# A change to a kernel

A Trainium2 kernel in Tile. Each change is traced through the code before it is run; then its result is given, and at the end why.

## The inputs

From the reference program:

~~~python
kernel_name = 'mk_gnn_preln_d1_gnn_r8_06bf6d'
_drawn_inputs = setup_inputs
def setup_inputs(seed: int=0):
    np.random.seed(seed)
    _w = jnp.asarray
    def _rec_inputs():
        import jax
        import jax.numpy as jnp
        _gk = jax.random.key(seed)
        x = -0.0003713 + 1 * jax.random.normal(jax.random.fold_in(_gk, 1), (12500, 256), jnp.float32)
        _s = jax.random.randint(jax.random.fold_in(_gk, 2), (100000,), 0, 12500, jnp.int32)
        _d = jax.random.randint(jax.random.fold_in(_gk, 3), (100000,), 0, 12500, jnp.int32)
        _loop = jnp.arange(12500, dtype=jnp.int32)
        src = jnp.concatenate([_s, _d, _loop])
        dst = jnp.concatenate([_d, _s, _loop])
        _o = jnp.argsort(dst, stable=True)
        src = src[_o]
        dst = dst[_o]
        edge_type_8 = jax.random.randint(jax.random.fold_in(_gk, 12), (212500,), 0, 8, jnp.int32)
        return (x, src, dst, edge_type_8)
    x, src, dst, edge_type_8 = _rec_inputs()
    def _L0_gnn_setup():
        import jax, jax.numpy as jnp
        import numpy as np
        N_NODES = 6250
        N_EDGES = 100000
        IN_FEAT = 256
        OUT_FEAT = 256
        NUM_RELS = 8
        ALPHA = 0.5
        key = jax.random.key(seed)
        k1, k2, k3, k4, k5, k6 = jax.random.split(key, 6)
        x = jax.random.normal(k1, (N_NODES, IN_FEAT), dtype=jnp.float32)
        edge_index = jax.random.randint(k2, (2, N_EDGES), 0, N_NODES, dtype=jnp.int64)
        edge_type = jax.random.randint(k3, (N_EDGES,), 0, NUM_RELS, dtype=jnp.int64)
        gain = float(np.sqrt(2.0))
        lim_w = gain * float(np.sqrt(6.0 / (IN_FEAT + OUT_FEAT)))
        weight = jax.random.uniform(k4, (NUM_RELS, IN_FEAT, OUT_FEAT), dtype=jnp.float32, minval=-lim_w, maxval=lim_w)
        loop_weight = jax.random.uniform(k5, (IN_FEAT, OUT_FEAT), dtype=jnp.float32, minval=-lim_w, maxval=lim_w)
        h_bias = jnp.zeros((OUT_FEAT,), dtype=jnp.float32)
        return {'edge_index': edge_index, 'x': x, 'edge_type': edge_type, 'weight': weight, 'h_bias': h_bias, 'loop_weight': loop_weight}
    _L0_gnn_all = _L0_gnn_setup()
    _L0_gnn_in = {k: v for k, v in _L0_gnn_all.items() if k in ('weight', 'h_bias', 'loop_weight')}
    del _L0_gnn_all
    return {'x': x, 'src': src, 'dst': dst, 'edge_type_8': edge_type_8, 'L0_gnn_weight': _L0_gnn_in['weight'], 'L0_gnn_h_bias': _L0_gnn_in['h_bias'], 'L0_gnn_loop_weight': _L0_gnn_in['loop_weight']}
def setup_inputs(seed=0):
    import zlib
    import numpy as np
    out = dict(_drawn_inputs(seed))
    spreads = {'L0_gnn_h_bias': (0.0, 0.31)}
    factors = {}
    for name, (base, spread) in spreads.items():
        noise = np.random.default_rng([zlib.crc32(name.encode()), seed]).standard_normal(out[name].shape)
        drawn = base * np.exp(spread * noise) if base else spread * noise
        out[name] = jnp.asarray(drawn.astype(out[name].dtype))
    for name, factor in factors.items():
        out[name] = (out[name] * factor).astype(out[name].dtype)
    return out
~~~

## The kernel

This version passes the check below. Parts that the changes do not touch are left out, as marked.

~~~python
import dataclasses
from contextlib import ExitStack
import concourse.bass as bass
import concourse.tile as tile
from concourse import mybir
from concourse.masks import make_identity, make_lower_triangular
from concourse._compat import with_exitstack
F32 = mybir.dt.float32
BF16 = mybir.dt.bfloat16
U8 = mybir.dt.uint8
I32 = mybir.dt.int32
AF = mybir.ActivationFunctionType
ALU = mybir.AluOpType
AX = mybir.AxisListType
PSUM = bass.MemoryType.PSUM
DRAM = bass.MemoryType.DRAM
SYNC_DEP = mybir.DependencyInfo(mybir.DependencyClass.Sync, mybir.DependencyReason.DATA)
DVE = mybir.EngineType.DVE
SP = mybir.EngineType.SP
ACT = mybir.EngineType.Activation
P = 128
EPS = 1e-5
# ... lines 23 to 29 stand in the diff
SHIFT = 7
LASTS = 22
PLACES = 32
TURNS = 256
NEAR = 8
WIN = 22
TAPER = 1
REACH = ((0, 13), (5, 17))
GROUP = 128
SLOTS = 6
CLEARED = 3
RING = GROUP * SLOTS
# ... lines 42 to 49 left out
CLOSE = 8
# ... lines 51 to 63 left out
PAIR = 2
# ... lines 65 to 70 left out
BATCH = 4
# ... lines 72 to 81 left out
ROOM = 5
SHARE = 1.15
OVERDUE = 24
REGS = 16
class Plan:
    def __init__(self, N, E):
        U = PAIR * P
        first = RAW * U
        self.parts = []
        if E > first:
            size = int((P * U - SPARE) * E / (E - N))
# ... lines 93 to 99 stand in the diff
        self.NT = NU * PAIR - (1 if self.EU <= P else 0)
        a = size / P if E > first else EDGES
        self.rate = N / E * a
# ... lines 103 to 109 stand in the diff
        self.starts = [0, *range(rest, N, GROUP)] if rest else list(range(0, N, GROUP))
        self.ends = self.starts[1:] + [N]
        self.NG = len(self.starts)
        self.last = [
            min([NU - 1, *(int((e + 2 - b) / a) + 1 for a, b in self.low)]) for e in self.ends]
        self.last[-1] = NU - 1
        self.first = [
            max(0, min(int((s - WIN - 2 - b) / a) for a, b in self.high) - 1) if s else 0
            for s in self.starts]
        self.blocks = [
            [k for k in range(1, NB)
# ... lines 121 to 128 stand in the diff
    E = src.shape[0]
    KC = D // P
    R = w.shape[2] // D
    with tc.tile_pool(name="gd", bufs=1, space=DRAM) as gd, \
            tc.tile_pool(name="gc", bufs=1) as gc, \
            tc.tile_pool(name="gs", bufs=1) as gs, \
            tc.tile_pool(name="gp", bufs=1, space=PSUM) as gp:
        hx = gd.tile([N * R, D], F32, name="hx")
        acc = gd.tile([N + P, D], F32, name="gacc")
        before = gc.tile([P, P], F32, name="before")
        make_lower_triangular(nc, before, val=1.0, diag=False)
        spare = gc.tile([P, 1], F32, name="spare")
        nc.gpsimd.iota(spare, pattern=[[0, 1]], base=N, channel_multiplier=1,
# ... lines 142 to 145 left out
        def at(a, start, n):
            return a[start : start + n] if isinstance(start, int) else a[bass.ds(start, n)]
        def nodes(d0, n):
            hr = gs.tile([P, D], F32, name="g_hr")
            nc.sync.dma_start(hr[:n], at(h32, d0, n))
            xr = gs.tile([P, D], F32, name="g_xr")
            nc.sync.dma_start(xr[:n], at(x, d0, n))
# ... lines 153 to 162 left out
            nc.sync.dma_start(at(acc, d0, n), xr[:n])
# ... lines 164 to 171 left out
            nc.sync.dma_start(
                at(hx.rearrange("(n r) d -> n r d", r=R), d0, n), hs[:n])
        def edges(e0, n):
            column = [[1, n], [1, 1]]
            c = {}
            for name, a in (("s", src), ("d", dst), ("t", etype)):
                i = gs.tile([P, 1], I32, name=f"g_{name}")
                nc.sync.dma_start(i[:n], at(a, e0, n).rearrange("(p q) -> p q", q=1))
# ... lines 180 to 182 left out
            nc.sync.dma_start(row[:n, :n], at(dst, e0, n).unsqueeze(0).to_broadcast([n, n]))
# ... lines 184 to 191 left out
            nc.vector.tensor_sub(away[:n], spare[:n], c["d"][:n])
# ... lines 193 to 209 left out
        for body, total in ((nodes, N), (edges, E)):
# ... lines 211 to 215 left out
        nc.sync.dma_start(out, acc[:N])
# ... lines 217 to 228 left out
):
    nc = tc.nc
    N, D = x.shape
    E = src.shape[0]
    R = weight.shape[0]
# ... lines 234 to 236 left out
    assert all(o + n <= WIN for o, n in REACH)
    assert KC * R * WIN <= 512
    plan = Plan(N, E)
    NT = plan.NT
    U = PAIR * P
    NU = plan.NU
    EU = plan.EU
    NB = plan.NB
    TB, SB = (R - 1).bit_length(), SHIFT
    assert R == 1 << TB and N << (TB + SB) < 1 << 24
    assert RAW <= P and RAW % REGS == 0 and WIDE - U < 1 << SB and BEFORE + EDGES < WIDE and PAIR * BEFORE <= WIDE - U
# ... lines 248 to 250 left out
    h32 = dram.tile([N, D], F32, name="h32")
    h32_bytes = h32.bitcast(U8).rearrange("n d -> (n d)").unsqueeze(0)
    const = ctx.enter_context(tc.tile_pool(name="const", bufs=1))
# ... lines 254 to 258 left out
    low = const.tile([P, NB], F32, name="low")
    high = const.tile([P, NB], F32, name="high")
    counts = const.tile([P, NB], F32, name="counts")
    line = const.tile([P, XG * GROUP], F32, name="line")
# ... lines 263 to 268 left out
    own = const.tile([P, 2], F32, name="own")
# ... lines 270 to 272 left out
    NK = -(-(N + plan.skew) // RING)
    wraps = const.tile([P, NK], F32, name="wraps")
    def row_of(u):
        return (0, u) if u < RAW else (1 + (u - RAW) // P, (u - RAW) % P)
    NARROWED = max(0, (row_of(NU - 1)[1] + 1 - TAPER) // PAIR * PAIR)
# ... lines 278 to 285 left out
    with ExitStack() as main:
# ... lines 287 to 292 left out
        small = main.enter_context(tc.tile_pool(name="small", bufs=4))
# ... lines 294 to 296 left out
        marks = main.enter_context(tc.tile_pool(name="marks", bufs=1))
        selves = main.enter_context(tc.tile_pool(name="selves", bufs=SLOTS + 1))
        types = main.enter_context(tc.tile_pool(name="types", bufs=2))
        ps_e = main.enter_context(tc.tile_pool(name="ps_e", bufs=1, space=PSUM))
        banks = [ps_e.tile([P, 512], F32, name=f"ps{i}") for i in range(BANKS)]
        ps_c = main.enter_context(tc.tile_pool(name="ps_c", bufs=1, space=PSUM))
        fixed = ps_c.tile([P, 512], F32, name="fixed")
        iota_f = fixed[:, :C]
        packed = fixed[:, C : C + WIDE].bitcast(I32)
        assert C + WIDE <= 512
        ps_d = main.enter_context(tc.tile_pool(name="ps_d", bufs=1, space=PSUM))
        pt = ps_d.tile([P, 512], F32, name="pt")
        ps_o = main.enter_context(tc.tile_pool(name="ps_o", bufs=1, space=PSUM))
        outs = [ps_o.tile([P, 2, D], F32, name=f"po{i}") for i in range(2)]
        msg, oh, offsets, kind = {}, {}, {}, {}
        firsts, stops, loops, marked, typed, gidx, col = {}, {}, {}, {}, {}, {}, {}
        added, zeroed, listed, finished = {}, {}, set(), set()
        single, fetches, stores = {}, {SP: [], ACT: []}, []
        counters = [tc.alloc_semaphore(f"rows{i}") for i in range(COUNTERS)]
        fetched, summed = {}, {}
        landings = [tc.alloc_semaphore(f"landed{i}") for i in range(LANDINGS)]
        landed = {}
        state = {"h32": None}
        runs = {}
        def in_run(kind, i, last):
            name, count = runs.get(kind, (None, 0))
            key = f"{kind}{count}"
            if last:
                if name is not None:
                    tc.declare_fence(i.ins, group=key)
                runs[kind] = (None, count + 1)
# ... lines 328 to 335 left out
        def fill_in(b):
            nat = filled_in[b] = natural()
            nat["spans"] = small.tile([P, 2], I32, name="spans")
            if b == NB - 1:
                rows_ = plan.parts[b - 1][2]
                for name in "std":
                    nc.vector.memset(nat[name][(rows_ - 1) // 64 * 64 :], N if name == "d" else 0)
                nc.vector.memset(nat["spans"][:, 1:2], N)
        def load_indices(b):
# ... lines 345 to 347 left out
            if b == 0:
                for name, a in (("s", src), ("d", dst), ("t", etype)):
                    nc.sync.dma_start(nat[name][:, :U], bass.AP(
                        tensor=a.tensor, offset=a.offset, ap=[[U, P], [1, U]]))
                return nat
            start, stop, rows_ = plan.parts[b - 1]
            half = rows_ // 2
            tail = b == NB - 1
            back = stop - (rows_ - half) * EDGES - BEFORE
            for name, a, more in (("s", src, 0), ("d", dst, 1), ("t", etype, 0)):
                for r, n, begin in ((0, half, start - BEFORE), (half, rows_ - half - tail, back)):
                    nc.sync.dma_start(nat[name][r : r + n, : WIDE + more], bass.AP(
                        tensor=a.tensor, offset=a.offset + begin, ap=[[EDGES, n], [1, WIDE + more]]))
                if tail:
                    begin = stop - EDGES - BEFORE
                    nc.sync.dma_start(
                        nat[name][rows_ - 1 : rows_, : E - begin],
                        a[begin:E].rearrange("(p q) -> p q", p=1))
# ... lines 366 to 370 left out
        def turned(got, cols, to):
# ... lines 372 to 376 left out
            return [lambda: shared(
                turn, [(2, lambda: nc.vector.tensor_copy(to(), pt[:, :U]))], wait=SETTLE)]
        def work_tile(got, name, tag, dtype=F32):
            got[name] = ep.tile(
                [P, U if tag == 3 else WIDE], dtype, tag=f"work{tag}", name=name)
            return got[name]
        def core(got, name):
            return got[name][:, BEFORE : BEFORE + EDGES]
# ... lines 385 to 390 left out
        def compacted(got, bit, bits, n):
            def step(k):
# ... lines 393 to 397 left out
            return [lambda k=k: step(k) for k in range(bits)]
        def sources(b, got):
            if b == 0:
                def copy():
                    nc.vector.tensor_copy(work_tile(got, "sf", 2)[:, :U], got["s"][:, :U])
                return [copy, *turned(
                    got, "sf", lambda: gidx.setdefault(b, idx.tile([P, U], I32, name="gidx")))]
# ... lines 405 to 407 left out
            def layout():
                start, stop, n = plan.parts[b - 1]
# ... lines 410 to 413 left out
                nc.vector.tensor_scalar(
                    steps[:, v], rank, float(EDGES - U), float(-BEFORE), op0=ALU.mult, op1=ALU.add)
                nc.vector.scalar_tensor_tensor(
                    steps[:, v], later[:, v], float((U - EDGES) * n), steps[:, v],
                    op0=ALU.mult, op1=ALU.add)
                nc.vector.tensor_scalar(
                    own[:, v], rank, float(half - 1), float(stop - start - n * EDGES),
                    op0=ALU.is_equal, op1=ALU.mult)
                nc.vector.tensor_scalar(own[:, v], own[:, v], float(EDGES), None, op0=ALU.add)
                if n < P:
                    beyond = small.tile([P, 1], F32, name="beyond")
                    nc.vector.tensor_scalar(
                        beyond, rank, float(n), float(-EDGES - 1), op0=ALU.is_ge, op1=ALU.mult)
                    nc.vector.tensor_tensor(own[:, v], own[:, v], beyond, op=ALU.add)
            def spans():
                start, stop, n = plan.parts[b - 1]
# ... lines 430 to 438 left out
                nc.vector.tensor_scalar(
                    got["again"], apart, float(n * U - (stop - start)), middle[:, v],
# ... lines 441 to 457 left out
            def unpacks():
                nc.vector.tensor_single_scalar(
                    work_tile(got, "from", 5, I32)[:, :U], packed[:, :U], TB + SB,
                    op=ALU.logical_shift_right)
                nc.vector.tensor_scalar(
                    work_tile(got, "sf", 2)[:, :U], got["from"][:, :U], 0.0, float(N - 1),
                    op0=ALU.max, op1=ALU.min)
                nc.vector.tensor_single_scalar(
                    work_tile(got, "rest", 3, I32)[:, :U], packed[:, :U], (1 << (TB + SB)) - 1,
# ... lines 467 to 469 left out
            return [rises, *([layout] if fresh else []), spans, stays, shifts, codes, packs, *compacted(got, TB, SB, WIDE), unpacks,
                    *turned(got, "sf", lambda: gidx.setdefault(b, idx.tile([P, U], I32, name="gidx"))),
                    *kept_sources(b, got)]
        def last_edges(b, got):
            if b == 0:
                return []
            def selves_():
                nc.vector.tensor_tensor(
                    work_tile(got, "same", 5)[:, :EDGES], core(got, "s"), core(got, "d"),
                    op=ALU.is_equal)
            def ends():
                nc.vector.scalar_tensor_tensor(
                    work_tile(got, "end", 2)[:, :EDGES], core(got, "rise"), 1.0, got["same"][:, :EDGES],
                    op0=ALU.is_equal, op1=ALU.mult)
            def ours():
                got["ends"] = small.tile([P, 1], F32, name="number")
# ... lines 486 to 501 left out
                stops[b] = small.tile([P, 1], F32, name="ends")
                nc.vector.tensor_tensor(stops[b], firsts[b], got["ends"], op=ALU.add)
# ... lines 504 to 512 left out
            def begins():
                at = work_tile(got, "at", 0, I32)[:, :LASTS]
# ... lines 515 to 524 left out
        def columns(b, got):
# ... lines 526 to 528 left out
            def bases():
                if b == 0:
                    got["first"] = got["d"][:, 0:1]
                else:
# ... lines 533 to 535 left out
                    got["first"] = small.tile([P, 1], F32, name="first")
                    nc.vector.tensor_tensor(got["first"], up, got["from_"], op=ALU.add)
                got["base"] = small.tile([P, 1], F32, name="base")
                nc.vector.tensor_scalar(
                    got["base"], got["first"], low[:, b : b + 1], high[:, b : b + 1],
                    op0=ALU.max, op1=ALU.min)
            def plain():
                nc.vector.tensor_scalar(
                    work_tile(got, "col", 2)[:, :U], got["d"][:, :U], got["base"], None,
# ... lines 545 to 555 left out
            def plain_typed():
                nc.vector.scalar_tensor_tensor(
                    got["col"][:, :U], got["col"][:, :U], float(R), got["t"][:, :U],
# ... lines 559 to 564 left out
            def plain_sum():
                nc.vector.memset(counts[:, b : b + 1], 0.0)
                nc.vector.tensor_reduce(
                    counts[:RAW, b : b + 1], got["there"][:RAW, :U], AX.X, ALU.add)
            def offs():
                off = small.tile([P, 1], F32, name="off")
                nc.vector.tensor_tensor(off, got["from_"], got["base"], op=ALU.subtract)
                got["add"] = small.tile([P, PAIR], F32, name="add")
                for i, (_, o, _) in enumerate(halves):
# ... lines 574 to 577 left out
            def fits():
                fit = got["fit"] = small.tile([P, 1], F32, name="fit")
                nc.vector.scalar_tensor_tensor(
                    core(got, "stay"), line[:, :EDGES], got["own"], core(got, "stay"),
                    op0=ALU.is_lt, op1=ALU.mult, accum_out=fit)
                nc.vector.tensor_scalar(
                    fit, fit, got["ends"], got["own"], op0=ALU.add, op1=ALU.is_equal)
                far = small.tile([P, 4], F32, name="far")
                checks = [(got["again"], 0, U)]
                nc.vector.tensor_tensor(far[:, 0:1], got["first"], got["base"], op=ALU.subtract)
# ... lines 588 to 591 left out
                checks += [(far[:, i : i + 1], least, greatest) for i, least, greatest in (
                    (0, 0, WIN), (1, -NEAR, WIN), (2, 0, WIDE - U), (3, 0, WIDE - U))]
# ... lines 594 to 598 left out
            def there():
                nc.vector.tensor_scalar(
                    work_tile(got, "there", 1)[:, :U], line[:, :U], got["again"], None, op0=ALU.is_ge)
            def moved():
                work_tile(got, "col", 2)
                for i, (h, _, _) in enumerate(halves):
                    nc.vector.tensor_scalar(
                        got["col"][:, h], got["rest"][:, h], got["add"][:, i : i + 1], 0.0,
                        op0=ALU.add, op1=ALU.max)
            def to():
                for i, (h, _, n) in enumerate(halves):
# ... lines 610 to 614 left out
            def final():
                nc.vector.tensor_tensor(
                    got["col"][:, :U], got["col"][:, :U], got["there"][:, :U], op=ALU.mult)
            def valid():
                got["valid"] = small.tile([P, 1], F32, name="valid")
                nc.vector.scalar_tensor_tensor(
                    got["there"][:, :U], got["col"][:, :U], 0.0, got["there"][:, :U],
                    op0=ALU.is_gt, op1=ALU.mult, accum_out=got["valid"])
            def all_():
                nc.vector.scalar_tensor_tensor(
                    got["valid"], got["ends"], float(LASTS), got["valid"], op0=ALU.min, op1=ALU.add)
                nc.vector.tensor_tensor(
                    counts[:, b : b + 1], got["valid"], got["fit"], op=ALU.mult)
            if b == 0:
                return [
                    *kept_sources(b, got), bases, plain, plain_from, plain_to, plain_typed, plain_final, plain_sum, *turned(
                        got, "col", lambda: col.setdefault(b, cols.tile([P, U], F32, name="cols")))]
            return [bases, offs, fits, there, moved, to, final, valid, all_,
                    *turned(got, "col", lambda: col.setdefault(b, cols.tile([P, U], F32, name="cols")))]
# ... lines 634 to 653 left out
        def verdict(got):
# ... lines 655 to 659 left out
            def differs():
                nc.vector.tensor_scalar(flag, pt[0:1, 0:1], float(E), None, op0=ALU.not_equal)
# ... lines 662 to 666 left out
        done = {"norm": 0, "weights": False, "late": [], "tile": None, "free": 0, "step": False}
        def shared(first, then, ready=lambda: True, wait=0):
            if done["tile"] is None:
                first()
# ... lines 671 to 673 left out
            jobs.append((first, list(then), ready, done["tile"] + wait, done["step"]))
        def advance(t):
            if active:
                at, f, _ = active[0]
                if t is None and writes:
                    writes.pop(0)[2]()
                elif (t is None or at <= t) and not writes:
                    active.pop(0)
                    f()
                    if not active:
                        done["free"] = done["tile"] + ROOM
                return
            for k, (first, then, ready, at, of_step) in enumerate(jobs):
                if ready() and (t is None or max(at, done["free"]) <= t):
                    jobs.pop(k)
                    first()
                    active.extend((done["tile"] + d, f, of_step) for d, f in then)
                    return
        def step():
            while held():
                advance(None)
            done["step"] = True
            background.pop(0)[1]()
            done["step"] = False
        def held():
            return any(j[-1] for j in active) or any(j[-1] for j in jobs)
        def prepare(b):
# ... lines 701 to 706 stand in the diff
            k = min(XG, (N - d) // P)
            pieces += [(d, k, P)] if k else []
            if (N - d) // P < XG and (N - d) % P:
                pieces.append((d + k * P, 1, N - d - k * P))
        def rows_of(a, i):
            d, k, n = pieces[i]
            return a[d : d + k * n].rearrange("(k p) d -> p k d", p=n)
        bunch = []
        def moments(rows_, n, then, begun=None):
            if not bunch:
                bunch.append(small.tile([P, 2 * BATCH, 6], F32, name="stats") if begun is None else begun)
# ... lines 718 to 721 left out
            for row in rows_:
# ... lines 723 to 725 left out
                bunch.append(([row], n, None))
            bunch.append(([], n, then))
        def moments_by_scalar(stats, rows_, first):
            n = len(rows_)
            slots = stats[:, first : first + n, :]
            nc.vector.memset(slots, 0.0)
            for k, row in enumerate(rows_):
                nc.scalar.activation(
                    unused, row, AF.Identity, scale=1.0 / D, accum_out=slots[:, k, 1:2])
            for k, row in enumerate(rows_):
# ... lines 736 to 739 left out
        def close():
            if not bunch:
                return []
            stats, parts = bunch[0], bunch[1:]
            bunch.clear()
            rows_ = [(row, n) for r, n, _ in parts for row in r]
# ... lines 746 to 758 left out
            def after():
# ... lines 760 to 762 left out
                for j, (row, n) in enumerate(rows_):
                    nc.scalar.activation(
                        row, row, AF.Relu, bias=shift[:n, j : j + 1], scale=rstd[:n, j : j + 1])
                for _, _, then in parts:
# ... lines 767 to 770 left out
        def load_rows(i):
            if i < len(pieces):
                _, k, n = pieces[i]
                j = i % STAGED - ROWS
                if j < 0:
                    xts[i] = rowp.tile([P, XG, D], F32, tag="rows", name="xt")
                else:
                    xts[i] = w.rearrange("p c (a k d) -> p (c a) k d", k=XG, d=D)[:, j, :, :]
                nc.sync.dma_start(xts[i][:n, :k, :], rows_of(x, i))
        def norm_rows(i):
            d, k, n = pieces[i]
            xt = xts.pop(i)
            def rest():
# ... lines 784 to 786 left out
            moments([xt[:n, j, :] for j in range(k)], n, rest)
# ... lines 788 to 795 left out
        def filled(t):
            _, half, _ = place_of(t)
            return min(P, EU - half * P) if t // PAIR == NU - 1 and NB > 1 else P
        def single_rows(t):
            return ((t == NT - 1 or in_turn(t) and t + 2 * NEAR < NT)
                    and state["h32"] is not None and t // QUAD * QUAD >= state["h32"] + LATE + AHEAD)
        def begin_fetch(t):
# ... lines 803 to 805 left out
            for r, n, name in SOURCES:
                engine = SP if name == "SP" else ACT
                fetches[engine].append((
                    done["tile"] + HOLD,
                    lambda r=r, n=n, engine=engine: load_sources(t, r, n, engine)))
        def gather(t):
# ... lines 812 to 819 left out
            if single_rows(t) and t not in fetched and t - done["tile"] >= FAR:
# ... lines 821 to 823 left out
            at = i * P + u
            n = filled(t)
            of = direct[:, i : i + 1] if t < PAIR else gidx[b][:, at : at + 1]
# ... lines 827 to 837 left out
        def goal(t):
            lead = max(NEXT, AHEAD - max(0, t - NARROW) // SLOPE)
            lead = min(lead, max(CLOSE, (NT - t) // ENDING))
            return min(t + lead + 1, STARTED + STEEP * (t // PAIR * PAIR))
        def load_sources(t, r0, count, engine):
            b, _, u = place_of(t)
            _, vals = nc.values_load_multi_w_load_instructions(
                single[b][u : u + 1, r0 : r0 + count], engines=[engine],
                min_val=0, max_val=(N - 1) * D * 4,
# ... lines 847 to 849 left out
            def fetch_row(i, v):
# ... lines 851 to 855 left out
                if i == 0 and k >= COUNTERS:
                    tc.add_manual_dep(
                        j.ins, summed[k - COUNTERS], SYNC_DEP, reason="counter is at rest")
            for i, v in reversed(list(enumerate(vals))):
                fetches[engine].insert(0, (0, lambda i=i, v=v: fetch_row(i, v)))
        def fetch(n):
            for list_ in fetches.values():
                for _ in range(n):
                    if list_ and list_[0][0] <= done["tile"]:
# ... lines 865 to 882 left out
        def load_offsets(u0):
            n = min(REGS, NU - u0)
            b, q = row_of(u0)
            _, vals = nc.values_load_multi_w_load_instructions(
                place[b][0:1, q : q + n], engines=[DVE], min_val=0, max_val=RING - 1,
                skip_runtime_bounds_check_because="clamped to the ring where it is computed")
            for i, v in enumerate(vals):
                offsets[u0 + i] = v
        def edge_sums(t):
# ... lines 892 to 898 left out
            first, width = (R * n for n in reach_of(t))
            end = t == NT - 1 or i == PAIR - 1
            free = added.get(t // PAIR - BANKS)
# ... lines 902 to 910 left out
            for c in range(KC):
                j = nc.tensor.matmul(
                    ps[:, c, first : first + width], m[:used, c * P : (c + 1) * P], o[:used, :width],
# ... lines 914 to 931 left out
        def add_sums(u, ps):
            empty = []
            for g in range(1, plan.NG):
                if plan.first[g] == u:
                    while plan.first[g] and (g, "slot") not in zeroed:
                        advance(None)
                    empty += [zeroed.pop(k) for k in [k for k in zeroed if k[0] == g]]
            at = offsets.pop(u)
            ps = ps.rearrange("p c (d r) -> p c r d", r=R)
            for c in [slice(0, KC)] if u < NU - 1 else [slice(c, c + 1) for c in range(KC)]:
                a = acc[:, c, :, bass.ds(at, WIN)]
# ... lines 943 to 945 left out
                added[u] = added[u, c.start] = i.ins
                for j in empty:
                    tc.add_manual_dep(i.ins, j.name, SYNC_DEP, reason="columns are empty")
        def slot(g):
            return (plan.starts[g] + plan.skew) % RING, plan.ends[g] - plan.starts[g]
        def clear(g):
# ... lines 952 to 954 left out
            zeroed[g, "slot"] = i.ins
        def turn_nodes(g, pool):
            n = plan.ends[g] - plan.starts[g]
            pst = pt[:, : KC * P].rearrange("p (c d) -> p c d", c=KC)
            def turn():
                rows_ = got["h", g // XG][:, g % XG, :]
# ... lines 961 to 967 left out
        def begin(g):
            s0, n = slot(g)
            q = g // XG
            o = plan.starts[g] - plan.starts[XG * q]
            turn, keep, pst = turn_nodes(g, selves)
            def own(r):
                of = typed[q][:, o : o + n].unsqueeze(1).to_broadcast([P, KC, n])
                i = nc.vector.scalar_tensor_tensor(
                    acc[:, :, r, s0 : s0 + n], of, float(r + 1), pst[:, :, :n],
                    op0=ALU.is_equal, op1=ALU.mult)
                in_run("own", i, r == R - 1)
                if r == R - 1:
                    zeroed[g, "slot"] = i.ins
            def write():
# ... lines 982 to 988 stand in the diff
            for k, b in enumerate(plan.blocks[q]):
                m = marks.tile([P, 2, XG * GROUP], BF16, tag=f"mark{k}", name="mark")
                for i, edge in enumerate((firsts[b], stops[b])):
                    in_run("marks", nc.vector.tensor_scalar(
                        m[:, i, :], line, edge, float(-plan.starts[XG * q]),
                        op0=ALU.subtract, op1=ALU.is_ge), b == plan.blocks[q][-1] and i == 1)
                marked[q].append((b, m))
        def find_types(q):
            def find():
                parts = [(b, m, i) for b, m in marked.pop(q) for i in range(2)]
                for b, m, i in parts:
                    in_run("types", nc.tensor.matmul(
                        pt[: PLACES + LASTS], loops[b][:, i, :], m[:, i, :],
                        start=(b, m, i) == parts[0], stop=(b, m, i) == parts[-1]),
                        (b, m, i) == parts[-1])
            def kinds_of():
                of = marks.tile([P, 2, XG * GROUP], BF16, tag="mark0", name="of")
                nc.vector.tensor_tensor(
                    of[:LASTS, 0, :].rearrange("p (h n) -> p h n", n=TURNS),
                    pt[PLACES : PLACES + LASTS, :].rearrange("p (h n) -> p h n", n=TURNS),
                    line[PLACES : PLACES + LASTS, :TURNS].unsqueeze(1).to_broadcast(
                        [LASTS, XG * GROUP // TURNS, TURNS]), op=ALU.is_equal)
                nc.vector.tensor_tensor(
                    of[:LASTS, 1, :], of[:LASTS, 0, :], pt[:LASTS, :], op=ALU.mult)
                marked[q] = of[:LASTS, 1, :]
            shared(find, [(2, kinds_of)])
            def spread():
                nc.tensor.matmul(pt, ones_b[:LASTS], marked.pop(q), start=True, stop=True)
            def types_of():
                typed[q] = types.tile([P, XG * GROUP], BF16, name="types")
                nc.vector.tensor_copy(typed[q], pt)
            shared(spread, [(1, types_of)], lambda: q in marked, wait=SETTLE)
        got = {}
        def shorts(q):
            return int(plan.ends[XG * q] - plan.starts[XG * q] < P)
        def load_groups(name, table, q):
            if XG * q >= plan.NG:
                return
            groups = list(range(XG * q, min(plan.NG, XG * (q + 1))))
            rows_ = got[name, q] = rowp.tile([P, XG, D], F32, tag="rows", name=f"{name}r")
            short = shorts(q)
            for g in groups[:short]:
                n = plan.ends[g] - plan.starts[g]
                nc.sync.dma_start(rows_[:n, g % XG, :], table[plan.starts[g] : plan.ends[g]])
            if groups[short:]:
                nc.sync.dma_start(
                    rows_[:, short : len(groups), :],
                    table[plan.starts[groups[short]] : plan.ends[groups[-1]]].rearrange(
                        "(k p) d -> p k d", p=P))
        def group_ahead(g):
            q, k = divmod(g, XG)
            def load(q):
                load_groups("x", x, q)
                if q < plan.typed:
                    load_groups("h", h32, q)
# ... lines 1044 to 1050 stand in the diff
                work.append((0.4, turned_nodes))
            if k == XG - 2:
                work.append((0.0, lambda: load(q + 1)))
            return work
        def wrap(g):
            i = nc.vector.tensor_add(
                acc[:, :, :, 0:WIN], acc[:, :, :, 0:WIN], acc[:, :, :, RING : RING + WIN])
            tc.add_manual_dep(i.ins, added[plan.last[g - 1]].name, SYNC_DEP, reason="sums complete")
            nc.vector.memset(acc[:, :, :, RING : RING + WIN], 0.0)
        def behind(i):
            tc.add_manual_dep(i.ins, latest["unit"], SYNC_DEP, reason="behind the last edges")
        def group_work(g):
            d0 = plan.starts[g]
            s0, n = slot(g)
            first_dep = set()
            final = plan.NG - 1 if plan.NG > SLOTS + 1 else None
            def biased(g):
                q, k = divmod(g, XG)
                n = plan.ends[g] - plan.starts[g]
                rows_ = got["x", q]
                nc.vector.tensor_add(rows_[:n, k, :], rows_[:n, k, :], outs[g % 2][:n, 1, :])
            def product(r, c, g=g):
                n = plan.ends[g] - plan.starts[g]
                if (r, c) == (R, 0):
                    while g == final and final - 2 not in finished:
                        late.pop(0)[1]()
                    got["out", g] = outs[g % 2][:, 0, :]
                if r == R:
                    while ("self", g) not in got:
                        advance(None)
# ... lines 1081 to 1087 left out
                if (r, c) == (R, 0) and g < 2:
                    tc.add_manual_dep(i.ins, done["bias"], SYNC_DEP, reason="one engine at a time")
                if r < R and c not in first_dep:
                    first_dep.update(range(KC) if g != final else [c])
                    of = added[plan.last[g]] if g != final else added[plan.last[g], c]
                    tc.add_manual_dep(i.ins, of.name, SYNC_DEP, reason="sums complete")
            def finish():
                finished.add(g)
                q, k = divmod(g, XG)
# ... lines 1097 to 1100 left out
                if final is not None and g != final and done["tile"] >= NT - HELD:
                    alone = rows_[:n, k, :]
                    stores.append((NT, lambda: nc.sync.dma_start(out[d0 : d0 + n], alone)))
                elif XG * (q + 2) >= plan.NG:
                    alone = rows_[:n, k, :]
                    stores.append((done["tile"] + STORE, lambda: nc.sync.dma_start(out[d0 : d0 + n], alone)))
                elif n < P:
                    nc.sync.dma_start(out[d0 : d0 + n], rows_[:n, k, :])
                elif k == XG - 1:
                    first = plan.starts[XG * q + shorts(q)]
                    to, of = out[first : d0 + n].rearrange("(k p) d -> p k d", p=P), rows_[:, shorts(q) :, :]
                    stores.append((done["tile"] + STORE, lambda: nc.sync.dma_start(to, of)))
                b = g + SLOTS
                q, k = divmod(b, XG)
                if b == XG * plan.typed:
# ... lines 1116 to 1124 stand in the diff
                        load_groups("h", h32, q + 1)
                    if k == XG - 2 and q >= plan.typed:
                        mark(q + 1)
                    if k == XG - 1 and q >= plan.typed:
                        find_types(q + 1)
            def last():
                done["late"].append((done["tile"] + REST, finish))
            def sooner(g):
                return final is not None and g > final - LOOPS
            if sooner(g + PAIR) and g + PAIR <= final:
                ended = finish
                def finish():
                    ended()
                    now = done["tile"]
                    for c in range(KC):
                        queue.append((now, now, 0.55, lambda c=c: product(R, c, g + PAIR)))
            work = []
            for r in ([] if sooner(g) else [R]) + list(range(R)):
                for c in range(KC):
                    work.append((0.55, lambda r=r, c=c: product(r, c)))
            if g == final:
                work = [(0.55, lambda r=r, c=c: product(r, c)) for c in range(KC) for r in range(R)]
            work.append((0.0, last))
            if final is not None and g == final - 1:
                work.append((0.0, lambda: biased(final)))
            return work
        with tc.manual_schedule():
            load = prepare(0)
            direct = const.tile([P, PAIR], I32, name="direct")
            with nc.allow_non_contiguous_dma(reason="one unit's indices, a column a tile"):
                nc.scalar.dma_start(direct, src[:U].rearrange("(i p) -> p i", p=P))
# ... lines 1156 to 1159 left out
            iota_i = marks.tile([P, XG * GROUP], I32, tag="mark0", name="iota_i")
            nc.gpsimd.iota(iota_i, pattern=[[1, XG * GROUP]], base=0, channel_multiplier=0)
            tid = small.tile([P, NB], I32, name="tid")
            nc.gpsimd.iota(tid[:, 0:1], pattern=[[0, 1]], base=0, channel_multiplier=1)
            nc.gpsimd.iota(tid[:, 1:], pattern=[[P, NB - 1]], base=RAW, channel_multiplier=1)
# ... lines 1165 to 1178 left out
            for bound, lines in ((low, plan.low), (high, plan.high)):
                whole = small.tile([P, NB], I32, name="whole")
                f = small.tile([P, NB], F32, name="bound_f")
                nc.vector.tensor_scalar(f, tid, *lines[0], op0=ALU.mult, op1=ALU.add)
                for a, b in lines[1:]:
# ... lines 1184 to 1186 left out
                nc.vector.tensor_scalar(
                    whole, f, 0.0, float(max(0, N - WIN)), op0=ALU.max, op1=ALU.min)
# ... lines 1189 to 1197 left out
            for i, (o, n) in enumerate(REACH):
# ... lines 1199 to 1213 left out
            for g in range(min(CLEARED, plan.NG)):
                clear(g)
            background += [(4 * (g - CLEARED), lambda g=g: clear(g))
                           for g in range(CLEARED, min(SLOTS, plan.NG))]
            def load_weights():
                bias_in = got["bias"] = rowp.tile([P, XG, D], F32, tag="rows", name="biasr")[:, 0, :]
# ... lines 1220 to 1226 left out
            def scale_weights():
                for o in outs:
                    i = nc.vector.tensor_copy(o[:, 1, :], got["bias"])
                done["bias"] = i.ins.name
# ... lines 1231 to 1233 left out
                done["weights"] = True
            def norms_end(t):
                state["h32"] = t + AHEAD
                load_weights()
                background.append((t + 6, scale_weights))
                background.sort(key=lambda a: a[0])
            def blocks_ahead(t):
                for b in range(1, NB):
                    if b == NB - 1 > 1 and t == PAIR * (RAW + P * (b - 1)) - PREP - SOONER:
                        fill_in(b)
                    if t == max(0, PAIR * (RAW + P * (b - 1)) - PREP):
                        for k, f in enumerate(prepare(b) if b > 1 else ahead):
                            if b > 1 or k:
                                background.append((t + ((LOADED if b > 1 else EARLY) + k if k else 0), f))
# ... lines 1248 to 1251 left out
            def batch(t, n=BATCH):
                done["scaled"] = t + n
# ... lines 1254 to 1263 left out
            def issue(t):
# ... lines 1265 to 1268 left out
                while queue and (budget > 0 and t >= queue[0][0] or t >= queue[0][1]):
# ... lines 1270 to 1274 left out
            late = done["late"]
            next_group = 0
            load_offsets(0)
            done["norm"] = FIRST
            for t in range(0, 2 * BATCH, BATCH):
                after += batch(t)
                while len(after) > 1:
# ... lines 1282 to 1284 left out
            for t in range(NT):
                done["tile"] = t
                if t + FAR >= gathered and single_rows(t + FAR):
                    begin_fetch(t + FAR)
                while gathered < min(NT, goal(t)):
                    gather(gathered)
                    gathered += 1
                while t < NT - HELD and stores and stores[0][0] <= t:
# ... lines 1293 to 1299 left out
                if t % BATCH == BATCH - 1:
                    if done["norm"] < len(pieces):
                        after = batch(t + 1 + BATCH)
                    elif done["scaled"] <= t + 1 + 2 * BATCH:
                        after = batch(done["scaled"], 2 * BATCH)
                        after.append(lambda t=done["scaled"]: begin_batch(t))
                elif done["norm"] < len(pieces):
                    for i in range(1 if NT > 400 else 20):
                        if done["norm"] < len(pieces):
                            norm_rows(done["norm"])
                            done["norm"] += 1
                            if t % BATCH % 2 or NT <= 400 or done["norm"] == len(pieces):
                                after += close()
                    if NT <= 400:
                        for f in after:
                            f()
                        after = []
                    if done["norm"] == len(pieces):
                        for f in after:
                            f()
                        after = []
                        norms_end(t)
# ... lines 1322 to 1329 stand in the diff
                    credit -= 0.83
                advance(t)
                while writes and credit > 0:
                    _, cost, f = writes.pop(0)
                    credit -= cost
                    f()
                if active:
                    advance(t)
                if not active:
                    advance(t)
                while (background and background[0][0] <= t and not held()
                       and (credit > 0 or background[0][0] <= t - OVERDUE)):
                    step()
# ... lines 1343 to 1345 left out
                if t % PAIR == PAIR - 1 or t == NT - 1:
                    waiting.append((t // PAIR, ps))
                while waiting and (len(waiting) > LAG or t >= NT - SOON * PAIR):
                    u, ps = waiting.pop(0)
                    add_sums(u, ps)
                    while (next_group < plan.NG and plan.last[next_group] <= u
                           and (done["weights"] or (NT <= 400 and done["norm"] == len(pieces)))):
                        g = next_group
                        while background and NT <= 400:
                            step()
                        until = PAIR * (plan.first[g + SLOTS] - 3) - REST if g + SLOTS < plan.NG else NT - 1
                        ready = t + max(0, min(DELAY, NT - 1 - t - 2 * DELAY))
                        if g >= plan.NG - SOON:
                            ready = t + (g < plan.NG - 1)
                        until = max(ready, min(until, ready + int(GROUP / plan.rate * PAIR)))
                        if g >= plan.NG - SOON:
                            until = min(until, ready + DELAY)
                        if g + 1 < plan.NG and (g + 1) % SLOTS == 0:
# ... lines 1364 to 1366 left out
                        if g + 1 < plan.NG:
                            work[-8:-8] = group_ahead(g + 1)
                        for c, f in work:
                            queue.append((ready, until, c, f))
# ... lines 1371 to 1373 left out
            while background:
                step()
            while held():
                advance(None)
            while stores:
                behind(stores.pop(0)[1]())
            state["general"] = nc.values_load(flag[0:1, 0:1], min_val=0, max_val=1)
            while queue or late:
# ... lines 1382 to 1385 left out
                while stores:
# ... lines 1387 to 1390 left out
def kernel(**inputs):
# ... lines 1392 to 1398 left out
    for name in _INS:
        a = _np.ascontiguousarray(inputs[name])
        arrays[f"in_{name}_dram"] = a
        args.append(nc.dram_tensor(f"in_{name}_dram", a.shape, _mybir.dt.from_np(a.dtype), kind="ExternalInput").ap())
    shape = tuple(inputs["x"].shape)
    args.append(nc.dram_tensor("out_0_dram", shape, _mybir.dt.float32, kind="ExternalOutput").ap())
# ... lines 1405 to 1408 left out
~~~

## The check

Each version is built for the chip and then run in the instruction-level simulator with its race detector on. The run must end, and the outputs must be finite and agree with the reference within bounds. A version can fail by a data race, a semaphore race, a deadlock, NaN or inf, wrong values, a read of memory that it has not written, or a refusal by the build. The simulator fills memory that was never written with NaN and refuses most reads of bytes that still belong to an earlier tile. Tile gives a tile its slot at its first write; tiles of one tag take their slots in the order in which the code first writes them, while other ready work may be reordered; a deadlock over slots is found when the kernel is built.

## Change 1, to the kernel above

~~~diff
--- before.py
+++ after.py
@@ -23,7 +23,7 @@
 ALPHA = 0.5
 XG = 4
 EDGES = 272
-RAW = 80
+RAW = 64
 SPARE = 42
 BEFORE = 32
 WIDE = 336
@@ -93,7 +93,9 @@
             whole = -(-(E - first) // size) - 1
             self.parts = [(first + k * size, first + (k + 1) * size, P) for k in range(whole)]
             at = first + whole * size
-            self.parts.append((at, E, -(-int((E - at) * (E - N) / E + SPARE) // U)))
+            rest, spare = (E - at) * (E - N) / E, SPARE * ((E - at) / size) ** 0.5
+            self.parts.append((at, E, -(-int(rest + spare) // U)))
+            assert spare - 1 <= self.parts[-1][2] * U - rest <= U - spare
         self.NU = NU = RAW + sum(n for _, _, n in self.parts) if E > first else -(-E // U)
         self.EU = U if E > first else E - (NU - 1) * U
         self.NB = NB = 1 + len(self.parts)
@@ -103,7 +105,8 @@
         s = 6.5 * (E / 4) ** 0.5 + EDGES
         lines = [(U, 0), (a, first - RAW * a)]
         last = (1.05 * a, 1.05 * (first - RAW * a) - 0.05 * E - 0.8 * EDGES + s)
-        self.low = [(a * N / E, (b - s) * N / E) for a, b in [*lines, last]]
+        begin = (0.95 * a, 0.95 * (first - RAW * a) - 0.8 * EDGES + s)
+        self.low = [(a * N / E, (b - s) * N / E) for a, b in [*lines, last, begin]]
         self.high = [(a * N / E, (b + s) * N / E) for a, b in lines]
         rest = N % GROUP if N > GROUP else 0
         self.skew = GROUP - rest if rest else 0
@@ -121,8 +124,11 @@
              if max(a * (RAW + P * (k - 1)) + b for a, b in self.low) <= e + NEAR
              and max(a * min(NU - 1, RAW + P * k - 1) + b for a, b in self.high) + WIN + LASTS + 2 >= s]
             for s, e in zip(self.starts[::XG], self.starts[XG::XG] + [N])]
-        self.typed = min([q for q, b in enumerate(self.blocks) if b], default=len(self.blocks))
-        assert XG * self.typed >= SLOTS
+        reach = max(a * RAW + b for a, b in self.low)
+        self.own = min([g for g, e in enumerate(self.ends) if reach <= e + NEAR], default=self.NG)
+        self.typed = -(-self.own // XG)
+        assert self.own >= SLOTS or self.NG <= SLOTS
+        assert not any(self.blocks[: self.own // XG])
 def general_path(tc, x, src, dst, etype, bias, out, h32, w, wl, ident):
     nc = tc.nc
     N, D = x.shape
@@ -701,6 +707,7 @@
             got = {}
             return [
                 lambda: got.update(load_indices(b)), *sources(b, got), *last_edges(b, got),
+                *([begin_mixed] if b == 1 and plan.own < XG * plan.typed else []),
                 *columns(b, got), *places(b, got), *(verdict(got) if b == NB - 1 else [])]
         pieces = []
         for d in range(0, N, XG * P):
@@ -982,7 +989,15 @@
                 for r in range(R):
                     writes.append((g, 0.42, lambda r=r: own(r)))
             shared(turn, [(2, write), (2, keep)], lambda: q in typed)
+        def begin_mixed():
+            done["step"] = False
+            mark(plan.typed - 1)
+            find_types(plan.typed - 1)
+            for g in range(plan.own, XG * plan.typed):
+                begin(g)
         def mark(q):
+            while marked:
+                advance(None)
             while any(b not in listed for b in plan.blocks[q]):
                 step()
             marked[q] = []
@@ -1044,7 +1059,7 @@
             work = []
             if g == 0:
                 work.append((0.0, lambda: load(0)))
-            if q < plan.typed:
+            if g < plan.own:
                 def turned_nodes():
                     turn, keep, _ = turn_nodes(g, early)
                     shared(turn, [(2, keep)])
@@ -1116,9 +1131,9 @@
                     mark(q)
                     find_types(q)
                 if b < plan.NG:
-                    if q < plan.typed:
+                    if b < plan.own:
                         clear(b)
-                    else:
+                    elif q >= plan.typed:
                         begin(b)
                 if q + 1 >= plan.typed and XG * (q + 1) < plan.NG:
                     if k == max(XG // 4, SLOTS - XG * q):
@@ -1322,8 +1337,8 @@
                 if t % QUAD == 2 and t + LEAD + QUAD - 2 < NT:
                     onehots(t + LEAD + QUAD - 2)
                     credit -= 0.89
-                if t % (PAIR * REGS) == 0 and t // PAIR + REGS < NU:
-                    load_offsets(t // PAIR + REGS)
+                if (t + PAIR * CLOSE) % (PAIR * REGS) == PAIR * CLOSE // 2 and t // PAIR + CLOSE // 2 < NU:
+                    load_offsets(t // PAIR + CLOSE // 2)
                 ps = edge_sums(t)
                 while late and late[0][0] <= t:
                     late.pop(0)[1]()
~~~

### Trace

1. The hunks in order.
 - `RAW` 80 → 64: plan sizes, block boundaries, `counts[:RAW]`.
 - Last part: its row count uses a scaled spare, with a new assert.
 - `begin`: a fourth line in `self.low` (clamp table `low`, `plan.last`, `plan.blocks`).
 - `self.own` is new; `typed` derives from it, with two asserts.
 - `prepare(1)` gains `begin_mixed`.
 - `begin_mixed` calls `mark`, `find_types`, `begin`; `mark` drains `marked` first (tags `mark{k}`, bank `pt`, `acc` slots).
 - `group_ahead` and `finish` test `plan.own`.
 - `load_offsets` runs at other tiles.

2. The parts. U = 256, first = 16384, size = int(32726·1.0625) = 34771. E − first = 196116, so whole = 5, at = 190239, and 22261 edges remain. rest = 20951.5 and spare = 42·√0.640 = 33.6, so int(20985.1) over 256 rounds up to 82 rows. The assert asks 32.6 ≤ 20992 − 20951.5 = 40.5 ≤ 222.4, which holds. NU = 64 + 640 + 82 = 786, NB = 7, NT = 1572.

3. Does the tail layout survive 82 rows? half = 41, and 82·272 = 22304, an overlap of 43, so the middle row owns 229 edges. The fill starts at 81 // 64 · 64 = 64, an aligned start, and covers row 81, which the shorter last DMA leaves partly unwritten. The remaining DMAs write rows 0–80. `counts[:64]` starts at partition 0 after a memset of the column. `RAW % REGS` is 0. Nothing is left unwritten in these lines.

4. The lower bound. s ≈ 1770 and a ≈ 271.65. In nodes, `low` is (15.06, −104), (15.98, −163), (16.78, −700) and the new (15.18, −69). At unit 64 the expected node is about 964 and the new line gives 903, a margin of 61. The spread there is about √(200000·0.077·0.923) ≈ 119 edges, or 7 nodes. Above unit 118 the older line is higher again. So the clamp does not lift a base above its first node on these draws, and `plan.last` uses the same lines that clamp the base. `lines[1:]` iterates over any number of lines.

5. The new group boundary. rest = 84, so ends run 84, 212, 340, 468, 596, 724, 852, 980. reach = 903 ≤ e + 8 first holds for 980, so own = 7 and typed = 2. 7 ≥ 6 passes. `blocks[0]` has e = 468 and 903 > 476, so it is empty and the last assert passes. `blocks[1]` has e = 980 and holds block 1.

6. Who fills group 7? finish(1) has b = 7: it is not below own, and q = 1 is not ≥ typed, so neither `clear` nor `begin` runs there. Only `begin_mixed` does, for `range(7, 8)`. Group 8 is still begun by finish(2). Group 6 is still cleared by finish(0). `group_ahead(7)` no longer produces an early self tile; `begin(7)`'s `keep` supplies one from `selves`, which has 7 buffers, and `product` loops on `("self", g)`.

7. Are the types of group 7 right, since raw units hold some of its self edges? `marked[1]` uses block 1's `firsts` and `stops` only. Nodes whose self edge lies in raw rows get no number from these marks and are added as plain edges. Under RAW = 80 group 8 (980–1108) straddled the boundary near node 1204 in the same sense, so the mixture is already expressed by the arithmetic.

8. Slot reuse. skew = 44; group 7's slot is (852 + 44) % 768 = 128, group 1's is 84 + 44 = 128. Could `own` overwrite group 1's sums before `product` reads them? No printed line ties `begin_mixed` to finish(1), so tile counts decide. last[1] = 19, so group 1 queues near tile 45, once weights are ready, with `until` at most 16 tiles after `ready`. `begin_mixed` sits behind loading, some twenty source steps and `last_edges`, in background begun at max(0, 128 − PREP) + EARLY. PREP, EARLY and DELAY are left out. Roughly, group 1 ends near tile 70.

9. The other side: `add_sums` at plan.first[7] = int((828 − 104)/15.06) − 1 = 47 loops `advance(None)` until `(7,"slot")` is in `zeroed`. `advance` never steps the background, so `begin_mixed` must have run before tile 2·(47 + LAG) + 1, about 100. If it has, `advance(None)` drains find, spread, turn and writes. `gather(128)` needs `gidx[1]` AHEAD tiles before 128, and `last_edges` follows the sources closely, so this lands plausibly in time. The window 70–100 is open as far as the printed lines show.

10. Does `mark`'s new loop terminate? `marked[1]` is set and `find_types(1)` is queued at once. `find` pops it, `kinds_of` sets it, and `spread`, ready on `q in marked`, pops it. A later `mark(2)` drains this first, so the single-buffer `mark0` is not rewritten before `spread` has read it in program order. `done["step"] = False` keeps these jobs out of `held()`, so `step()` does not wait on them. In the other order, `mark(2)` first, `find_types(2)` is queued right after it, and the nested loop drains it too. Both terminate.

11. Is `got["h", 1]` there for `turn`? `group_ahead(2)`, in group 1's work, loads x and h for q = 1 (`1 < typed`). That is the window of step 8 again. Group 7's read of the h tile now comes earlier than it did in group 6's work, so the `rows` slot is not held longer.

12. `load_offsets`: (t + 16) % 32 == 8 gives t = 24, 56, …, with u0 = 12 + 4 = 16, 32, …. Unit 16's sums come at tile 33 or later, so its offset exists. Unit 64 loads at t = 120, after `place[1]` must exist, later than the old rule's 96. Last: t = 1560, u0 = 784, n = 2, row (6, 80), inside 82. No unit is missed or loaded twice, and no batch of 16 crosses a block, since 64 and 128 are multiples of 16. Sixteen registers may overlap four to eight older ones, where the old rule overlapped up to a whole batch.

13. Weighing. Plan arithmetic, asserts, offsets and the marks handshake close. PE and VectorE accesses to `pt` go through a Tile tile, whose order follows the trace. The riskiest access is `own` writing group 7's slot, bounded by group 1's work on one side and by the `zeroed` loop on the other; its timing constants are not printed. A miss could give wrong values early or an endless build loop late. The estimated window makes a pass the likelier result.

Verdict before the run: it passes the check (chance of passing: 69 in 100).

### Result

The version deadlocked.

~~~text
DeadlockException: Deadlock detected!
Tile of_2158 (needed by I-2159, InstTensorTensor from kernel.py::1021) is waiting for a slot of tag 'mark0' of pool 'marks' (bufs=1); all of that tag's slots are held by mark_2137.
If the tiles on a line above must be live at the same time, raise bufs= for their tag or give some of them another tag.
  line 1420, in kernel: with _tile.TileContext(nc) as tc:
~~~

## Trying a fix

The message: `of_2158`, written by `kinds_of`, waits for the single `mark0` slot, held by `mark_2137`. That holder is a mark of another batch, written between one batch's `find` and its `kinds_of`. Step 10 read this handshake wrongly. `find` does `marked.pop(q)`, and `kinds_of` refills the key only two offsets later; the loop `while marked: advance(None)`, added by the change, therefore stops right after `find`. The new marks need their own `find` to be released; that writes `pt`, so it must follow the `kinds_of` that reads `pt`: a cycle. `begin_mixed` brings the second chain, beside `mark(2)`. The drain also precedes `step()`, which can queue jobs after it. Repair: keep the key until `spread` pops it, and drain after the steps. A second buffer would leave the order as it is.

~~~diff
--- before.py
+++ after.py
@@ -997,8 +997,8 @@
                 begin(g)
         def mark(q):
+            while any(b not in listed for b in plan.blocks[q]):
+                step()
             while marked:
                 advance(None)
-            while any(b not in listed for b in plan.blocks[q]):
-                step()
             marked[q] = []
             for k, b in enumerate(plan.blocks[q]):
@@ -1011,5 +1011,5 @@
         def find_types(q):
             def find():
-                parts = [(b, m, i) for b, m in marked.pop(q) for i in range(2)]
+                parts = [(b, m, i) for b, m in marked[q] for i in range(2)]
                 for b, m, i in parts:
                     in_run("types", nc.tensor.matmul(
~~~

The drain now ends only after `spread` has read `of`, so no mark enters `mark0` between `find` and `kinds_of`. The early key cannot start `spread` too soon: its job stands behind `find`, and `advance` takes no job while `active` holds `kinds_of`. A mark without a queued `find_types` would loop forever, but those pairs lie apart. The remaining risk is what the deadlock hid: slot 128 of group 7, `selves` buffers, or a race in the `pt` order. Chance of passing: 72 in 100.

The patched version passed the check.

The run confirms that with both hunks the build ends and the check passes; the patched version was not run on a chip. The patch cures the fault. A `mark` may now pull jobs ahead of their tiles. Neither hunk was run alone. The message does not show that `mark_2137` came "between one batch's `find` and its `kinds_of`", and whether `step()` meets `begin_mixed` there rests on left-out lines that fill `listed`. If it does, the later batch's mark is written even before the earlier batch's `find`, and it still comes ahead of that batch's `of`, with the same cycle.

## Why change 1 failed

Tile hands out a tag's slots in the order of first writes, and tag `mark0` has one slot, shared by the mark of the first block in `plan.blocks[q]` and by `of`. A batch must therefore write its `of` before the next batch's mark takes that slot.

In the printed code before the change only `finish` called `mark`, for one batch of `XG` groups after another, and its calls lie at least two groups' work apart. That spacing, not a printed guard, kept the batches separate. `begin_mixed` runs from `background`, tied to no `finish`.

On a chip. The build stops while the instructions are being ordered, so no program exists and nothing reaches a chip.

The trace in hindsight. Step 10 visited the right loop and went wrong. It listed `find`, `kinds_of` and `spread` in turn and took the loop to run through all three. The condition is tested after every `advance(None)`, so the trip that runs `find` is already the last. Stepping the loop trip by trip beside `shared(find, [(2, kinds_of)])` would have shown this.

Its sentence that `mark0` "is not rewritten before `spread` has read it in program order" is false, and so is its claim that the nested loop drains the other order too. It asked only whether the loop ends, not what is still pending at the exit. Step 13 repeated the error with "the marks handshake close".

The recounted plan figures hold: 82 rows, NU = 786, own = 7, and `load_offsets` at t = 24, 56. Step 8's slot worry was not what the message reports. Step 7's example is off: node 1204 lies in group 9 (1108–1236), so group 8 (980–1108) did not straddle that boundary; this has no part in the deadlock.

To carry over. When a change guards a one-buffer tag with a loop on a bookkeeping dict, step the loop one call at a time and check, at the moment its condition turns false, which queued job still has to write a tile of that tag.
